# A change to a kernel

A Trainium2 kernel in raw Bass. Each change is traced through the code before it is run; then its result is given, and at the end why.

## The inputs

From the reference program:

~~~python
kernel_name = 'mk_gnn_resnorm_d2_gnn_r8_460da1'
~~~

The reference program's inputs, by name, type and shape:

~~~text
x: float32 [12500, 64]
src: int32 [400000]
dst: int32 [400000]
edge_attr_3: float32 [400000, 3]
L0_gnn_g: float32 [64, 192]
L0_gnn_mu: float32 [3, 3]
L0_gnn_sigma: float32 [3, 3]
L0_gnn_root_w: float32 [64, 64]
L0_gnn_bias: float32 [64]
L1_gnn_W_self1: float32 [64, 64]
L1_gnn_W_neigh1: float32 [64, 64]
L1_gnn_b1: float32 [64]
L1_gnn_W_self2: float32 [64, 64]
L1_gnn_W_neigh2: float32 [64, 64]
L1_gnn_b2: float32 [64]
~~~

## The kernel

This version passes the check below. Parts that the changes do not touch are left out, as marked.

~~~python
from contextlib import ExitStack
import concourse.bass as bass
from concourse import mybir
F32 = mybir.dt.float32
I32 = mybir.dt.int32
I16 = mybir.dt.int16
F16 = mybir.dt.float16
BF16 = mybir.dt.bfloat16
ALU = mybir.AluOpType
ACT = mybir.ActivationFunctionType
AX_X = mybir.AxisListType.X
P = 128
D = 64
K = 3
A = 3
TN = 125
LN_EPS = 1e-5
SIGMA_EPS = 1e-14
def gnn_kernel(nc, x, src, dst, attr, g, mu, sigma, root_w, bias, w_self1, w_neigh1, b1,
               w_self2, w_neigh2, b2, out):
    N = x.shape[0]
    E = src.shape[0]
    NT = N // TN
    NB = E // P
    CH = 125
    BC = NB // CH
    SB = 5
    NS = BC // SB
# ... lines 29 to 56 stand in the diff
        def sb(name, shape, dt=F32):
            return ctx.enter_context(nc.sbuf_tensor(name, shape, dt))
        def ps(name, shape):
            return ctx.enter_context(nc.psum_tensor(name, shape, F32))
        def sem(name):
            return ctx.enter_context(nc.semaphore(name))
        src_col = sb("src_col", [P, NB], I16)
        dst_col = sb("dst_col", [P, NB], I16)
        w_now = sb("w_now", [P, 2, K, BC])
        key_col = sb("key_col", [P, PB + PAD])
# ... lines 67 to 99 stand in the diff
        t_nat = [wide[0:CH, j * BC * P:(j + 1) * BC * P] for j in range(3)]
# ... lines 101 to 122 stand in the diff
        bias_t = sb("bias_t", [P, 3, D])
# ... lines 124 to 131 stand in the diff
        ptr = [[ps(f"ptr{s}{h}", [P, 512]) for h in range(2)] for s in range(2)]
        pout = [ps(f"pout{s}", [P, 512]) for s in range(2)]
        s_load = sem("s_load")
        s_src = sem("s_src")
        s_attr = sem("s_attr")
        s_const = sem("s_const")
        s_pre = sem("s_pre")
        s_sq = sem("s_sq")
        s_wexp = sem("s_wexp")
        s_nat = [sem(f"s_nat{f}") for f in range(7)]
        s_wdram = sem("s_wdram")
        s_first = sem("s_first")
# ... lines 144 to 158 stand in the diff
        s_wt = sem("s_wt")
        s_wp = sem("s_wp")
        s_tab = sem("s_tab")
        s_v = sem("s_v")
        s_table = sem("s_table")
        common = ("idx", "gath0", "gath1", "gfree", "local", "oh", "ohused", "added")
        sage = ("done", "a0", "a1", "afree0", "afree1", "dense", "split", "splitv")
        passes = [{k: sem(f"s{p}_{k}") for k in common + more} for p, more in enumerate((
            ("wg", "w0", "w1", "done"), sage, sage, (), ()))]
        common = ("catv", "tr", "eva", "mm", "z", "fin")
        epis = [{k: sem(f"e{p}_{k}") for k in common + more} for p, more in enumerate((
            ("x0", "x1", "evv", "keep", "finv", "fina"), ("cata",), ("cata", "finv", "fina")))]
        s_out = sem("s_out")
        s_tick = sem("s_tick")
        s_tickv = sem("s_tickv")
        block = ctx.enter_context(nc.Block())
        FIELDS = 7
        EV = [(k, min(4, BC - k)) for k in range(0, BC, 4)]
# ... lines 177 to 183 stand in the diff
                body(i * 2, 0, i)
                body(i * 2 + 1, 1, i)
                if after:
                    after()
            if n % 2:
                body(n - 1, 0, n // 2)
        def counter(eng, name):
            r = eng.alloc_register(name)
            eng.reg_mov(r, 0)
            return r
        def within(v, lo, hi, why):
            return nc.s_assert_within(v, lo, hi, skip_runtime_bounds_check_because=why)
        def number(eng, j, lo, hi):
            return eng.value_load(num_i[0:1, j:j + 1], min_val=lo, max_val=hi)
        T_N, Q2, Q3, BAD = range(4)
# ... lines 199 to 205 left out
        def epilogue_act(act, n):
            e = epis[n]
            last = 2 * D if n == 0 else 0
            def group(c, s, i):
# ... lines 210 to 226 left out
            if n != 1:
# ... lines 228 to 230 left out
                act.activation(stat[0:TN, 2, :], stat[0:TN, 1, :], ACT.Sqrt, bias=eps_t[0:TN, :],
                               scale=1.0 / D).then_inc(e["fina"], 1)
        def epilogue_dve(dve, n, link):
# ... lines 234 to 239 left out
            def group(c, s, i):
# ... lines 241 to 263 left out
            if n == 0:
                dve.wait_ge(e["keep"], NG + 2)
                nc.vector.tensor_tensor(a, a, b, ALU.add).then_inc(e["finv"], 1)
                dve.wait_ge(e["fina"], 1)
                link(nc.vector.tensor_tensor(a, b, c, ALU.add))
            else:
                link(nc.vector.tensor_tensor(a, a, b, ALU.add))
                dve.sem_inc(e["finv"], 1)
            link(nc.vector.tensor_reduce(stat[0:TN, 0, :], a, AX_X, ALU.add))
            link(nc.vector.tensor_scalar(stat[0:TN, 0, :], stat[0:TN, 0, :], 1.0 / D, None, ALU.mult))
            nc.vector.tensor_tensor(a, a, stat[0:TN, 0, :, None].broadcast_to([TN, NT, D]), ALU.subtract).then_inc(e["finv"], 1)
            dve.wait_ge(e["fina"], 2 if n == 0 else 1)
            dve.wait_ge(e["finv"], 2)
            nc.vector.tensor_reduce(stat[0:TN, 1, :], b, AX_X, ALU.add).then_inc(e["finv"], 1)
            dve.wait_ge(e["fina"], 3 if n == 0 else 2)
# ... lines 279 to 285 stand in the diff
                with sp.Fori(0, n, 1) as t:
                    for h in range(2):
                        sp.wait_ge(m[f"afree{h}"], t + 1)
# ... lines 289 to 291 left out
        def split_act(act, n):
# ... lines 293 to 296 left out
            act.sem_inc(m["split"], 1)
            for k in range(K):
                if k:
                    act.wait_ge(m["splitv"], k)
                act.copy(split[0:TN, :, k, :], feat if k == 0 else rest).then_inc(m["split"], 1)
        def split_dve(n, link):
# ... lines 303 to 309 left out
            e.wait_ge(m["split"], K + 1)
        @block.sync
        def _(sp):
            nat = lambda a: a.rearrange("(q e) -> q e", q=CH)
            sp.dma_start(dst_nat.bitcast(I32), nat(dst)).then_inc(s_load, 16)
            sp.dma_start(attr_nat.rearrange("p e a -> p (e a)"),
                         attr.rearrange("(q e) a -> q (e a)", q=CH)).then_inc(s_attr, 16)
            sp.dma_start(src_nat.bitcast(I32), nat(src)).then_inc(s_src, 16)
# ... lines 318 to 322 left out
                sp.dma_start(t[0:D, :], a).then_inc(s_wt, 16)
                sp.dma_start(t[D:P, :], b).then_inc(s_wt, 16)
            sp.wait_ge(s_evv, (len(evs) + 1) // 2)
# ... lines 326 to 335 stand in the diff
                sp.dma_start(w_now[:, s], w_dram[:, :, bass.ds(c * BC, BC)]).then_inc(passes[0][f"w{s}"], 16)
            pairs(sp, CH, load_w)
            xg = x.rearrange("(t p) d -> p t d", p=TN)
            e = epis[0]
            def load_x(c, s, i):
                sp.wait_ge(e["tr"], c + 1)
                sp.wait_ge(e["keep"], c + 1)
                sp.dma_start(cat[0:TN, s, :, 3 * D:4 * D],
                             xg[:, bass.ds(c * GT, GT), :]).then_inc(e[f"x{s}"], 16)
            pairs(sp, NG, load_x)
            sp.wait_ge(epis[0]["fin"], 1)
            sp.dma_start(table1.rearrange("(t p) d -> p t d", p=TN), acc[0:TN, :, 0:D]).then_inc(s_table, 16)
            load_counts(sp, passes[1])
            sp.wait_ge(epis[1]["fin"], 1)
            sp.dma_start(table2.rearrange("(t p) d -> p t d", p=TN), acc[0:TN, :, 2 * D:3 * D]).then_inc(s_table, 16)
            load_counts(sp, passes[2])
            sp.wait_ge(epis[2]["fin"], 1)
            sp.dma_start(out.rearrange("(t p) d -> p t d", p=TN), acc[0:TN, :, 0:D]).then_inc(s_out, 16)
            sp.wait_ge(s_out, 16)
        @block.gpsimd
        def _(pool):
            nc.gpsimd.iota(iota[:], pattern=[[1, P]], base=0, channel_multiplier=0,
                           allow_small_or_imprecise_dtypes=True).then_inc(s_const, 1)
            nc.gpsimd.iota(pidx[:], pattern=[[1, 1]], base=0, channel_multiplier=1,
                           allow_small_or_imprecise_dtypes=True).then_inc(s_const, 1)
            nc.gpsimd.iota(tile_base[:], pattern=[[TN, NT]], base=0, channel_multiplier=0,
# ... lines 362 to 368 stand in the diff
                    pool.wait_ge(m["gfree"], c + 1)
                    pool.sem_inc(s_tick, 1)
                    nc.gpsimd.tensor_copy(idx[:, s, :], src_col[:, bass.ds((c + first) * BC, BC)]).then_inc(m["idx"], 1)
                    pool.wait_ge(m["idx"], c + 1)
                    pool.sem_inc(s_tick, 1)
# ... lines 374 to 386 left out
        def _(act):
# ... lines 388 to 393 left out
            for j in range(K * A):
                if j:
                    act.wait_ge(s_sq, 2 * j)
                act.activation(sq_nat, attr_nat[:, :, j % A], ACT.Square,
                               bias=consts[0:CH, 0, j:j + 1]).then_inc(s_sq, 1)
            act.wait_ge(s_sq, 2 * K * A)
            for k in range(K):
                act.activation(w_nat[:, k, :], w_nat[:, k, :], ACT.Exp).then_inc(s_nat[4 + k], 1)
            for n, (f, k, m) in enumerate(evs):
                if n % 2:
                    evacuate(act, n, f, k, m, s_eva)
# ... lines 405 to 431 stand in the diff
                    split_act(act, n)
        @block.tensor
        def _(pe):
# ... lines 435 to 441 stand in the diff
            for n, (f, k, m) in enumerate(evs):
                if k == 0:
                    pe.wait_ge(s_nat[f], 1)
                if n >= 4:
                    pe.wait_ge(s_eva if n % 2 else s_evv, (n - 4) // 2 + 1)
                for j in range(m):
                    nq = nats[f].shape[0]
                    t = pe.transpose(banks[n % 4][:, j * nq:(j + 1) * nq],
                                     nats[f][:, (k + j) * P:(k + j + 1) * P], ident[0:nq, 0:nq])
# ... lines 451 to 465 stand in the diff
                def chunk(c, s, i):
                    many = pe.value_load(win_tab[0:1, 1, bass.ds(c + first, 1)], min_val=1, max_val=NT)
                    with pe.Fori(0, many, 1):
                        w = within(pe.snap(windows), 0, NT * CH, "windows so far")
                        if n:
                            pe.wait_ge(m[f"gath{s}"], 16 * BC * (i + 1))
                        pe.wait_ge(m["added"], within(pe.snap(adds), 0, NT * CH, "sums so far") + 1)
                        for t in range(NS):
                            if n == 0:
                                pe.wait_ge(m["wg"], c * NS + t + 1)
                            pe.wait_ge(m["oh"], w * NS + t + 1)
                            for b in range(SB):
                                moving = wgath[:, t * SB + b, :] if n == 0 else gath[:, s, t * SB + b, :]
                                mm = pe.matmul(sums[0:TN, 0:width], onehot[:, t, b, 0:TN], moving,
                                               start=(t == 0 and b == 0), stop=(t == NS - 1 and b == SB - 1))
# ... lines 481 to 507 stand in the diff
                    q3 = number(pe, Q3, 1, NT // LP + 2)
                    tiles = number(pe, T_N, 0, MOST)
                    with pe.Fori(0, q3, 1):
                        t = within(pe.snap(tile_no), 0, NT, "tiles so far")
                        with pe.If(t < tiles):
                            pe.wait_ge(m["split"], 4)
                            pe.wait_ge(m["added"], within(pe.snap(adds), 0, NT * CH, "sums so far") + 1)
                            for h in range(2):
                                pe.wait_ge(m[f"a{h}"], t * 16 + 16)
                                for q in range(HALF * h, HALF * h + HALF):
                                    mm = pe.matmul(cells[:, 0:K * D], tile_a[0:TN, q, :], split[0:TN, q, :, :],
                                                   start=(q == 0), stop=(q == SQ - 1))
                                mm.then_inc(m[f"afree{h}"], 1)
                            pe.reg_add(adds, adds, 1)
# ... lines 522 to 537 stand in the diff
                def group(c, s, i):
                    if n:
# ... lines 540 to 559 left out
        def _(dve):
            chain = [0]
            def link(ins):
                chain[0] += 1
                ins.then_inc(s_v, 1)
                dve.wait_ge(s_v, chain[0])
# ... lines 566 to 568 left out
            link(nc.vector.tensor_scalar(consts[:, 0, :], musig[:, 0, :], -1.0, None, ALU.mult))
            link(nc.vector.tensor_tensor(consts[:, 1, :], musig[:, 1, :], musig[:, 1, :], ALU.mult))
            dve.wait_ge(s_const, 3)
# ... lines 572 to 579 stand in the diff
            nc.vector.tensor_copy(src_nat, src_nat.bitcast(I32)).then_inc(s_nat[0], 1)
            d0, d1, d2 = (t[0:PC] for t in t_nat)
            whole = d1.bitcast(I16)[:, 0:BC * P]
# ... lines 583 to 596 left out
            for f in (2, 3):
                dve.sem_inc(s_nat[f], 1)
            for j in range(K * A):
                k, a = divmod(j, A)
                dve.wait_ge(s_sq, 2 * j + 1)
                if a == 0:
                    nc.vector.tensor_scalar(w_nat[:, k, :], sq_nat, consts[0:CH, 3, j:j + 1], None,
                                            ALU.mult).then_inc(s_sq, 1)
                else:
                    nc.vector.scalar_tensor_tensor(w_nat[:, k, :], sq_nat, consts[0:CH, 3, j:j + 1],
                                                   w_nat[:, k, :], ALU.mult, ALU.add).then_inc(s_sq, 1)
# ... lines 608 to 618 stand in the diff
                link(nc.vector.tensor_scalar(unused, first_dst, group_first[0:TN, j:j + 1], None, ALU.is_lt,
# ... lines 620 to 629 stand in the diff
            link(nc.vector.tensor_scalar(sq_t[0:CH], span[0:CH], 1.0 / TN, None, ALU.mult))
            link(nc.vector.tensor_copy(spi[0:CH], sq_t[0:CH]))
            link(nc.vector.tensor_copy(sq_t[0:CH], spi[0:CH]))
# ... lines 633 to 640 left out
            nc.vector.tensor_scalar(win[0:CH, 1:2], win[0:CH, 1:2], 1.0, None, ALU.add).then_inc(s_wp, 1)
            for n, (f, k, m) in enumerate(evs):
                if n % 2 == 0:
# ... lines 644 to 713 stand in the diff
                dve.sem_inc(m["gfree"], 2)
                dve.sem_inc(m["added"], 1)
                def chunk(c, s, i):
                    tile0 = dve.value_load(win_tab[0:1, 0, bass.ds(c + first, 1)], min_val=0, max_val=NT - 1)
                    many = dve.value_load(win_tab[0:1, 1, bass.ds(c + first, 1)], min_val=1, max_val=NT)
                    if n == 0:
                        dve.wait_ge(m[f"w{s}"], 16 * (i + 1))
                        dve.wait_ge(m[f"gath{s}"], 16 * BC * (i + 1))
                        for t in range(NS):
                            sl = slice(t * SB, (t + 1) * SB)
                            w = w_now[:, s, :, sl].rearrange("p k b -> p b k")
                            nc.vector.tensor_tensor(
                                wgath[:, sl, 0:K * D].rearrange("p b (k d) -> p b k d", k=K),
                                gath[:, s, sl, :][:, :, None, :].broadcast_to([P, SB, K, D]),
                                w[:, :, :, None].broadcast_to([P, SB, K, D]), ALU.mult).then_inc(m["wg"], 1)
                        dve.wait_ge(m["wg"], c * NS + NS)
                        dve.sem_inc(m["gfree"], 1)
                    with dve.Fori(0, many, 1) as w:
                        k = within(dve.snap(windows), 0, NT * CH, "windows so far")
                        tile = within(tile0 + w, 0, NT - 1, "tile0 + many <= NT")
                        nc.vector.tensor_scalar(local[:], dst_col[:, bass.ds((c + first) * BC, BC)],
                                                tile_base[:, bass.ds(tile, 1)], None,
                                                ALU.subtract).then_inc(m["local"], 1)
                        dve.wait_ge(m["local"], k + 1)
                        for t in range(NS):
                            nc.vector.tensor_tensor(
                                onehot[:, t, :, 0:TN],
                                iota[:, None, 0:TN].broadcast_to([P, SB, TN]),
                                local[:, t * SB:(t + 1) * SB, None].broadcast_to([P, SB, TN]),
                                ALU.is_equal).then_inc(m["oh"], 1)
                        dve.wait_ge(m["ohused"], k * NS + NS)
                        dve.wait_ge(m["added"], within(dve.snap(adds), 0, NT * CH, "sums so far") + 1)
                        a = acc[0:TN, bass.ds(tile, 1), lo:lo + width].rearrange("p t d -> p (t d)")
                        nc.vector.tensor_tensor(a, sums[0:TN, 0:width], a, ALU.add).then_inc(m["added"], 1)
                        dve.reg_add(windows, windows, 1)
                        dve.reg_add(adds, adds, 1)
# ... lines 750 to 756 stand in the diff
                m = passes[n]
                def dense_adds():
                    q3 = number(dve, Q3, 1, NT // LP + 2)
                    tiles = number(dve, T_N, 0, MOST)
                    with dve.Fori(0, q3, 1):
                        t = within(dve.snap(tile_no), 0, NT, "tiles so far")
                        with dve.If(t < tiles):
                            tile = within(t, 0, NT - 1, "below tiles")
                            dve.wait_ge(m["afree1"], t + 2)
                            dve.wait_ge(m["added"], within(dve.snap(adds), 0, NT * CH, "sums so far") + 1)
                            nc.vector.tensor_reduce(dense_sum[0:TN, :],
                                                    cells[0:TN, 0:K * D].rearrange("p (k d) -> p d k", k=K),
                                                    AX_X, ALU.add).then_inc(m["dense"], 1)
                            dve.wait_ge(m["dense"], t + 1)
                            a = acc[0:TN, bass.ds(tile, 1), D:2 * D].rearrange("p t d -> p (t d)")
                            nc.vector.tensor_tensor(a, a, dense_sum[0:TN, :], ALU.add).then_inc(m["added"], 1)
# ... lines 773 to 778 left out
                else:
                    split_dve(n, link)
                    link(nc.vector.memset(acc[0:TN, :, D:2 * D], 0.0))
                    for h in range(2):
                        dve.sem_inc(m[f"afree{h}"], 1)
# ... lines 784 to 802 stand in the diff
def kernel(**inputs):
    import numpy as np
# ... lines 805 to 817 left out
~~~

## The check

Each version is built for the chip and then run in the instruction-level simulator with its race detector on. The run must end, and the outputs must be finite and agree with the reference within bounds. A version can fail by a data race, a semaphore race, a deadlock, NaN or inf, wrong values, a read of memory that it has not written, or a refusal by the build. The simulator fills memory that was never written with NaN and refuses most reads of bytes that still belong to an earlier tile.

## Change 1, to the kernel above

~~~diff
--- before.py
+++ after.py
@@ -29,28 +29,30 @@
     GT = 4
     NG = NT // GT
     assert NT * TN == N and NB * P == E and CH * BC == NB and NS * SB == BC and NG * GT == NT
-    PC = 50
+    PC = 61
     PB = PC * BC
     PAD = 3
     GN = 5
     TG = TN // GN
-    PAIRS = CH // 2
     GP = 21
     NGT = TN * GP
     SQ = N // TN
     CW = SQ * GN
     KEY = 512
-    EXACT = 2048
-    SAFE = EXACT // (2 * P)
+    GB = 3
+    GI = 5
+    SLOTS = 3
     HALF = SQ // 2
-    MOST = 60
-    STORED = MOST + -(-2 * PAIRS // TG)
+    MOST = 58
+    STORED = MOST + -(-CH * GI // TG)
     LP = (CH - PC) // 2
-    assert CW <= KEY and NGT >= PAIRS * (TG * NT // PAIRS + 2) and (LP + 1) * 2 > CH - PC
+    Q2_MAX = -(-MOST * TG // (GI * CH))
+    assert CW <= KEY and NGT >= CH * GI * Q2_MAX and (LP + 1) * 2 > CH - PC and TG % GI == 0
+    assert GI * GB % SLOTS == 0
     AW = K * D + 1
     table1 = nc.dram_tensor("table_x1", [N, D], F32).ap()
     w_dram = nc.dram_tensor("edge_weights", [P, K, NB], F32).ap()
-    group_dram = nc.dram_tensor("group_table", [2, NGT], I32).ap()
+    group_dram = nc.dram_tensor("group_table", [NGT], I32).ap()
     counts = nc.dram_tensor("counts", [STORED, TN, SQ, P], F16).ap()
     table2 = nc.dram_tensor("table_h", [N, D], F32).ap()
     with ExitStack() as ctx:
@@ -67,33 +69,41 @@
         sp_col = sb("sp_col", [P, PB + PAD])
         acc = sb("acc", [P, NT, AW])
         gath = sb("gath", [P, 2, BC, D])
-        wide = sb("wide", [P, SQ * K * D // 2])
+        TILE = SQ * P // 2
+        wide = sb("wide", [P, BC * AW + 2 * TILE + 1])
+        stored = wide[:, BC * AW + 1:BC * AW + 1 + 2 * TILE].bitcast(F16) \
+            .rearrange("p (j s d) -> p j s d", j=2, s=SQ)
+        tile_a = stored[:, 1]
         wgath = wide[:, 0:BC * AW].rearrange("p (b a) -> p b a", b=BC)
         w_col = wide[:, 0:K * NB].rearrange("p (k b) -> p k b", k=K)
-        split = wide[:].bitcast(BF16).rearrange("p (s k d) -> p s k d", s=SQ, k=K)
-        tile_a = sb("tile_a", [P, SQ, P], F16)
-        cell_oh = sb("cell_oh", [P, 2, KEY], F16)
-        sp_oh = sb("sp_oh", [P, 2, P], F16)
-        iota_h = sb("iota_h", [P, KEY], F16)
-        zero_h = sb("zero_h", [P, P], F16)
-        key_base = sb("key_base", [P, 1])
+        split = wide[:, 0:SQ * K * D // 2].bitcast(BF16).rearrange("p (s k d) -> p s k d", s=SQ, k=K)
+        cell_oh = sb("cell_oh", [P, SLOTS, CW], F16)
+        small = cell_oh[:].rearrange("p n c -> p (n c)")[:, 0:2 * (5 * NT + D)].bitcast(F32)
+        stat = small[:, 0:4 * NT].rearrange("p (j t) -> p j t", j=4)
+        rcount = small[:, 4 * NT:5 * NT]
+        dense_sum = small[:, 5 * NT:5 * NT + D]
+        sp_oh = sb("sp_oh", [P, GI, GB, TN], F16)
+        iota_h = sb("iota_h", [P, CW], F16)
+        key_base = sb("key_base", [P, GI])
+        key_rel = sb("key_rel", [P, GI, GB])
+        one_col = sb("one_col", [P, 1])
         group_first = sb("group_first", [P, GP + 1])
         below = sb("below", [P, GP + 1])
-        gtab = sb("gtab", [P, 3, GP])
-        gtab_i = sb("gtab_i", [P, 2, GP], I32)
-        cell_max = sb("cell_max", [P, 2])
-        bad_col = sb("bad_col", [P, 1])
-        row = sb("row", [1, 3, P])
+        gtab = sb("gtab", [P, GP])
+        gtab_i = sb("gtab_i", [P, GP], I32)
+        bad_col = sb("bad_col", [P, 2])
         num = sb("num", [1, 8])
         num_i = sb("num_i", [1, 8], I32)
-        dense_sum = sb("dense_sum", [P, D])
         onehot = sb("onehot", [P, NS, SB, P])
+        flat_oh = onehot[:].rearrange("p n b c -> p (n b c)")
+        row = flat_oh[0:1, 0:4 * P].rearrange("o (j c) -> o j c", j=4)
+        steps = flat_oh[0:1, 4 * P:5 * P]
         idx = sb("idx", [P, 2, BC], I32)
         local = sb("local", [P, BC])
         acc_flat = acc[:].rearrange("p t a -> p (t a)")
         attr_nat = acc_flat[0:CH, 0:A * BC * P].rearrange("p (e a) -> p e a", a=A)
         w_nat = acc_flat[0:CH, A * BC * P:2 * A * BC * P].rearrange("p (k e) -> p k e", k=K)
-        ab = tile_a[:].rearrange("p s d -> p (s d)").bitcast(F32)
+        ab = wide[:, BC * AW + 1 + TILE:BC * AW + 1 + 2 * TILE]
         dst_nat = ab[0:CH, 0:BC * P]
         src_nat = ab[0:CH, BC * P:2 * BC * P]
         sq_nat = onehot[:].rearrange("p n b c -> p (n b c)")[0:CH, 0:BC * P]
@@ -101,22 +111,20 @@
         gflat = gath[:].rearrange("p s b d -> p (s b d)")
         first_dst = gflat[0:TN, 0:PB]
         unused = gflat[0:TN, BC * P // 2:BC * P // 2 + PB]
-        group_tab = acc[TN:TN + 1].rearrange("o t a -> o (t a)")[:, 0:2 * NGT].bitcast(I32) \
-            .rearrange("o (j g) -> o j g", j=2)
+        group_tab = acc[TN:TN + 1].rearrange("o t a -> o (t a)")[:, 0:NGT].bitcast(I32)
         assert 2 * A * BC * P <= NT * AW and PB <= BC * P // 2
         musig = sb("musig", [P, 2, K * A])
         consts = sb("consts", [P, 4, K * A])
         iota = sb("iota", [P, P])
         pidx = sb("pidx", [P, 1])
         ident = sb("ident", [P, P])
-        later = sb("later", [P, P])
         tile_base = sb("tile_base", [P, NT])
         span = sb("span", [P, 2])
         spi = sb("spi", [P, 2], I32)
         sq_t = sb("sq_t", [P, 2])
         fix = sb("fix", [P, 2])
         win = sb("win", [P, 2])
-        win_tab = sb("win_tab", [1, 3, P], I32)
+        win_tab = sb("win_tab", [1, 2, P], I32)
         cat = wide[:, 0:2 * GT * 2 * P].rearrange("p (s t c) -> p s t c", s=2, t=GT)
         catT = onehot[:].rearrange("p n b c -> p (n b c)")[:, 0:4 * GT * TN] \
             .rearrange("p (s h t q) -> p s h t q", s=2, h=2, t=GT)
@@ -124,8 +132,6 @@
         w0 = sb("w0", [P, 2, D])
         w1 = sb("w1", [P, D])
         w2 = sb("w2", [P, D])
-        rcount = sb("rcount", [P, NT])
-        stat = sb("stat", [P, 4, NT])
         eps_t = sb("eps_t", [P, 1])
         sums = ps("sums", [P, 512])
         cells = ps("cells", [P, 512])
@@ -144,15 +150,15 @@
         s_gdram = sem("s_gdram")
         s_gtab = sem("s_gtab")
         s_base = sem("s_base")
-        s_cready = sem("s_cready")
+        s_rel = sem("s_rel")
+        s_cell = sem("s_cell")
+        s_abs = sem("s_abs")
+        s_sp = sem("s_sp")
+        s_stored = sem("s_stored")
         s_cused = sem("s_cused")
-        s_cells = sem("s_cells")
         s_evac = sem("s_evac")
         s_aout = sem("s_aout")
-        s_cmax = sem("s_cmax")
         s_start = sem("s_start")
-        s_flag = sem("s_flag")
-        s_high = sem("s_high")
         s_tr = sem("s_tr")
         s_evv = sem("s_evv")
         s_eva = sem("s_eva")
@@ -177,7 +183,9 @@
         evs = [(f, k, m) for f in range(FIELDS) for k, m in EV]
         nats = [src_nat, dst_nat, t_nat[2][0:PC], t_nat[0][0:PC]] + [w_nat[:, k, :] for k in range(K)]
         cols = [src_col[:], dst_col[:], key_col[:, 0:PB], sp_col[:, 0:PB]] + [w_col[:, k, :] for k in range(K)]
-        firsts = [pout[0], pout[1], cells]
+        firsts = [pout[0], pout[1], cells, sums]
+        FB = 512 // PC
+        group_cells = [cells, pout[0], pout[1], ptr[0][0], ptr[0][1]]
         banks = [ptr[0][0], ptr[0][1], ptr[1][0], ptr[1][1]]
         def pairs(eng, n, body, after=None):
             with eng.Fori(0, n // 2, 1) as i:
@@ -279,7 +287,7 @@
             link(nc.vector.reciprocal(stat[0:TN, 3, :], stat[0:TN, 2, :]))
             nc.vector.tensor_tensor(a, a, stat[0:TN, 3, :, None].broadcast_to([TN, NT, D]), ALU.mult).then_inc(e["fin"], 1)
         def load_counts(sp, m):
-            sp.wait_ge(s_flag, 2)
+            sp.wait_ge(s_tab, 1)
             with sp.If(number(sp, BAD, 0, 1) < 1):
                 sp.wait_ge(m["split"], 1)
                 n = number(sp, T_N, 1, MOST)
@@ -326,10 +334,9 @@
             sp.wait_ge(s_eva, len(evs) // 2)
             sp.dma_start(w_dram, w_col).then_inc(s_wdram, 16)
             sp.wait_ge(s_gtab, 1)
-            for j in range(2):
-                sp.dma_start(group_dram[j].rearrange("(q g) -> q g", q=TN), gtab_i[0:TN, j, :]).then_inc(s_gdram, 16)
-            sp.wait_ge(s_gdram, 32)
-            sp.dma_start(group_tab, group_dram.rearrange("(o j) g -> o j g", o=1)).then_inc(s_gdram, 16)
+            sp.dma_start(group_dram.rearrange("(q g) -> q g", q=TN), gtab_i[0:TN, :]).then_inc(s_gdram, 16)
+            sp.wait_ge(s_gdram, 16)
+            sp.dma_start(group_tab, group_dram.rearrange("(o g) -> o g", o=1)).then_inc(s_gdram, 16)
             sp.wait_ge(s_wdram, 16)
             def load_w(c, s, i):
                 sp.wait_ge(passes[0]["gfree"], c + 1)
@@ -362,7 +369,7 @@
                            allow_small_or_imprecise_dtypes=True).then_inc(s_const, 1)
             nc.gpsimd.iota(group_first[0:TN, :], pattern=[[GN, GP + 1]], base=0, channel_multiplier=GN * GP,
                            allow_small_or_imprecise_dtypes=True).then_inc(s_const, 1)
-            nc.gpsimd.iota(iota_h[:], pattern=[[1, KEY]], base=0, channel_multiplier=0,
+            nc.gpsimd.iota(iota_h[:], pattern=[[1, CW]], base=0, channel_multiplier=0,
                            allow_small_or_imprecise_dtypes=True).then_inc(s_const, 1)
             def gather_chunks(m, n, first, many):
                 def gather(c, s, i):
@@ -405,27 +412,52 @@
             act.wait_ge(s_evv, (len(evs) + 1) // 2)
             act.wait_ge(s_eva, len(evs) // 2)
             act.wait_ge(s_start, 1)
-            column, tile_no, group_no = (counter(act, x) for x in ("column", "tile_no", "group_no"))
+            act.wait_ge(s_gdram, 32)
+            column, tile_no, half, group_no = (
+                counter(act, x) for x in ("column", "tile_no", "half", "group_no"))
+            first_block = [act.alloc_register(f"act_first{u}") for u in range(GI)]
             def store_groups():
-                q2 = number(act, Q2, 1, NGT // PAIRS)
+                q2 = number(act, Q2, 1, Q2_MAX)
                 with act.Fori(0, q2, 1):
-                    g = within(act.snap(group_no), 0, NGT, "as many groups as PAIRS * q2")
-                    j = within(act.snap(column), 0, TN - GN, "cleared at the end of a tile")
-                    act.wait_ge(s_cells, g + 1)
-                    act.copy(tile_a[0:TN, :, bass.ds(j, GN)],
-                             cells[0:TN, 0:CW].rearrange("p (s j) -> p s j", j=GN)).then_inc(s_evac, 1)
-                    act.reg_add(group_no, group_no, 1)
-                    act.reg_add(column, column, GN)
-                    with act.If(j >= TN - GN):
+                    g = within(act.snap(group_no), 0, NGT - GI, "GI * CH * q2 groups")
+                    j = within(act.snap(column), 0, TN - GI * GN, "cleared at the end of a tile")
+                    s = within(act.snap(half), 0, 1, "0 and 1 in turn")
+                    act.reg_load(first_block, group_tab[0:1, bass.ds(g, GI)])
+                    def source_one_hots(u):
+                        b = within(act.snap(first_block[u]), 0, PB - 1, "a block")
+                        act.wait_ge(s_cused, (g + u) * GB + GB)
+                        for i in range(GB):
+                            act.activation(sp_oh[:, u, i, :], iota_h[:, 0:TN], ACT.Abs,
+                                           bias=sp_col[:, bass.ds(b + i, 1)], scale=-1.0).then_inc(s_abs, 1)
+                        act.wait_ge(s_abs, (g + u) * GB + GB)
+                        act.activation(sp_oh[:, u], sp_oh[:, u], ACT.Relu, bias=one_col[:],
+                                       scale=-1.0).then_inc(s_sp, 1)
+                    def evacuate_cells(u):
+                        act.wait_ge(s_cused, (g + u) * GB + GB + GI * GB)
+                        act.copy(stored[0:TN, bass.ds(s, 1), :, bass.ds(j + u * GN, GN)]
+                                 .rearrange("p o s j -> p (o s) j"),
+                                 group_cells[u][0:TN, 0:CW].rearrange("p (s j) -> p s j", j=GN)).then_inc(s_evac, 1)
+                    source_one_hots(0)
+                    act.wait_ge(s_aout, within(act.snap(tile_no), 0, STORED - 1, "tiles begun") * 16 + 16)
+                    for u in range(1, GI):
+                        source_one_hots(u)
+                        evacuate_cells(u - 1)
+                    evacuate_cells(GI - 1)
+                    act.reg_add(group_no, group_no, GI)
+                    act.reg_add(column, column, GI * GN)
+                    with act.If(j >= TN - GI * GN):
                         t = within(act.snap(tile_no), 0, STORED - 1, "as many tiles as groups / TG")
-                        act.wait_ge(s_evac, g + 2)
+                        act.wait_ge(s_evac, g + 2 * GI)
                         act.dma_start(counts[bass.ds(t, 1)].rearrange("o p s d -> (o p) s d"),
-                                      tile_a[0:TN]).then_inc(s_aout, 16)
-                        act.wait_ge(s_aout, t * 16 + 16)
+                                      stored[0:TN, bass.ds(s, 1)].rearrange("p o s d -> p (o s) d")).then_inc(s_aout, 16)
                         act.reg_mov(column, 0)
                         act.reg_add(tile_no, tile_no, 1)
-            with act.Fori(0, PAIRS, 1):
+                        act.reg_mov(half, 1 - s)
+            with act.Fori(0, CH, 1):
                 store_groups()
+            act.wait_ge(s_evac, within(act.snap(group_no), 0, NGT, "groups so far") + GI)
+            act.wait_ge(s_aout, within(act.snap(tile_no), 0, STORED, "tiles so far") * 16 + 32)
+            act.sem_inc(s_stored, 1)
             for n in range(3):
                 epilogue_act(act, n)
                 if n < 2:
@@ -435,7 +467,7 @@
             pe.wait_ge(s_v, 4)
             pe.wait_ge(s_nat[1], 1)
             for k in range(BC):
-                t = pe.matmul(firsts[k // 10][0:TN, k % 10 * PC:(k % 10 + 1) * PC],
+                t = pe.matmul(firsts[k // FB][0:TN, k % FB * PC:(k % FB + 1) * PC],
                               dst_nat[0:PC, k * P:k * P + 1].broadcast_to([PC, TN]), ident[0:PC, 0:PC],
                               start=True, stop=True)
             t.then_inc(s_first, 1)
@@ -451,15 +483,16 @@
                 t.then_inc(s_tr, 1)
             pe.wait_ge(s_wp, 1)
             for o, c, r in ((sums[0:1, 0:P], win[0:CH, 0:1], ident), (sums[0:1, P:2 * P], win[0:CH, 1:2], ident),
-                            (sums[0:1, 2 * P:3 * P], win[0:CH, 1:2], later), (sums[0:1, 3 * P:4 * P], sq_t[0:CH, 1:2], ident),
+                            (sums[0:1, 2 * P:3 * P], sq_t[0:CH, 1:2], ident),
                             (cells[0:1, 0:P], span[0:CH, 0:1], ident), (cells[0:1, P:2 * P], span[0:CH, 1:2], ident),
-                            (cells[0:1, 2 * P:3 * P], bad_col[0:CH, :], ident)):
+                            (cells[0:1, 2 * P:3 * P], bad_col[0:CH, 0:1], ident),
+                            (cells[0:1, 3 * P:4 * P], bad_col[0:CH, 1:2], ident)):
                 t = pe.matmul(o[:, 0:CH], c, r[0:CH, 0:CH], start=True, stop=True)
             t.then_inc(s_wp, 1)
             pe.wait_ge(s_tab, 1)
-            windows, adds, pair_no, group_no, tile_no = (
-                counter(pe, x) for x in ("pe_windows", "pe_adds", "pe_pairs", "pe_groups", "pe_tiles"))
-            def sum_chunks(m, n, first, number_of, after=None):
+            windows, adds, group_no, tile_no = (
+                counter(pe, x) for x in ("pe_windows", "pe_adds", "pe_groups", "pe_tiles"))
+            def sum_chunks(m, n, first, number_of, after_chunk=None, after_pair=None):
                 width = AW if n == 0 else D
                 pe.reg_mov(windows, 0)
                 pe.reg_mov(adds, 0)
@@ -481,27 +514,24 @@
                             mm.then_inc(m["ohused"], 1)
                         pe.reg_add(windows, windows, 1)
                         pe.reg_add(adds, adds, 1)
-                pairs(pe, number_of, chunk, after)
-            pe.wait_ge(s_gdram, 48)
+                    if after_chunk:
+                        after_chunk()
+                pairs(pe, number_of, chunk, after_pair)
+            pe.wait_ge(s_gdram, 32)
             pe.wait_ge(s_start, 1)
             def count_groups():
-                q2 = number(pe, Q2, 1, NGT // PAIRS)
+                q2 = number(pe, Q2, 1, Q2_MAX)
                 with pe.Fori(0, q2, 1):
-                    g = within(pe.snap(group_no), 0, NGT - 1, "as many groups as PAIRS * q2")
-                    n2 = pe.value_load(group_tab[0:1, 1, bass.ds(g, 1)], min_val=1, max_val=PB)
-                    pe.wait_ge(s_evac, g + 1)
-                    pe.wait_ge(s_cready, within(pe.snap(pair_no), 0, PB + NGT, "pairs so far") * 4 + 2)
-                    pe.matmul(cells[0:TN, 0:CW], zero_h[:, 0:TN], iota_h[:, 0:CW], start=True, stop=False)
-                    with pe.Fori(0, n2, 1):
-                        k = within(pe.snap(pair_no), 0, PB + NGT, "pairs so far")
-                        for u in range(2):
-                            pe.wait_ge(s_cready, k * 4 + 2 * u + 2)
-                            pe.matmul(cells[0:TN, 0:CW], sp_oh[:, u, 0:TN], cell_oh[:, u, 0:CW],
-                                      start=False, stop=False).then_inc(s_cused, 1)
-                        pe.reg_add(pair_no, pair_no, 1)
-                    pe.matmul(cells[0:TN, 0:CW], zero_h[:, 0:TN], iota_h[:, 0:CW],
-                              start=False, stop=True).then_inc(s_cells, 1)
-                    pe.reg_add(group_no, group_no, 1)
+                    g = within(pe.snap(group_no), 0, NGT - GI, "GI * CH * q2 groups")
+                    for u in range(GI):
+                        pe.wait_ge(s_evac, g + u + 1)
+                        pe.wait_ge(s_sp, g + u + 1)
+                        for i in range(GB):
+                            n = u * GB + i
+                            pe.wait_ge(s_cell, g * GB + n + 2)
+                            pe.matmul(group_cells[u][0:TN, 0:CW], sp_oh[:, u, i, :], cell_oh[:, n % SLOTS, :],
+                                      start=(i == 0), stop=(i == GB - 1)).then_inc(s_cused, 1)
+                    pe.reg_add(group_no, group_no, GI)
             for n in range(3):
                 m = passes[n]
                 def dense_tiles():
@@ -522,16 +552,12 @@
                             pe.reg_add(tile_no, tile_no, 1)
                 if n == 0:
                     sum_chunks(m, n, 0, CH, count_groups)
-                    pe.wait_ge(m["done"], 1)
-                    pe.wait_ge(s_evac, within(pe.snap(group_no), 0, NGT, "groups so far") + 1)
-                    pe.matmul(cells[0:1, 0:TN], cell_max[0:TN, 0:1], ident[0:TN, 0:TN],
-                              start=True, stop=True).then_inc(s_high, 1)
+                    pe.wait_ge(s_stored, 1)
                 else:
-                    pe.wait_ge(s_flag, 2)
                     with pe.If(number(pe, BAD, 0, 1) > 0):
                         sum_chunks(passes[2 + n], n, 0, PC)
                     pe.reg_mov(tile_no, 0)
-                    sum_chunks(m, n, PC, CH - PC, dense_tiles)
+                    sum_chunks(m, n, PC, CH - PC, None, dense_tiles)
                 e = epis[n]
                 pe.wait_ge(s_wt, 16 * 11)
                 weights = [[w0[:, 0, :], w0[:, 1, :]], [w1[:]], [w2[:]]][n]
@@ -572,8 +598,7 @@
             nc.vector.tensor_scalar(consts[:, 2, :], consts[:, 1, :], SIGMA_EPS, -2.0, ALU.add, ALU.mult)
             nc.vector.memset(eps_t[:], LN_EPS)
             link(nc.vector.tensor_scalar(ident[:], iota[:], pidx[:, 0:1], None, ALU.is_equal))
-            nc.vector.reciprocal(consts[:, 3, :], consts[:, 2, :])
-            link(nc.vector.tensor_scalar(later[:], iota[:], pidx[:, 0:1], None, ALU.is_gt))
+            link(nc.vector.reciprocal(consts[:, 3, :], consts[:, 2, :]))
             dve.wait_ge(s_load, 16)
             nc.vector.tensor_copy(dst_nat, dst_nat.bitcast(I32)).then_inc(s_nat[1], 1)
             dve.wait_ge(s_src, 16)
@@ -608,11 +633,11 @@
             dve.wait_ge(s_sq, 2 * K * A)
             fall = sq_nat[:, 0:BC * P - 1]
             link(nc.vector.tensor_tensor(fall, dst_nat[:, 0:BC * P - 1], dst_nat[:, 1:BC * P], ALU.is_gt))
-            link(nc.vector.tensor_reduce(bad_col[0:CH], fall, AX_X, ALU.max))
+            link(nc.vector.tensor_reduce(bad_col[0:CH, 0:1], fall, AX_X, ALU.max))
             dve.wait_ge(s_first, 1)
-            for j in range(0, BC, 10):
-                c = min(10, BC - j) * PC
-                nc.vector.tensor_copy(first_dst[:, j * PC:j * PC + c], firsts[j // 10][0:TN, 0:c])
+            for j in range(0, BC, FB):
+                c = min(FB, BC - j) * PC
+                nc.vector.tensor_copy(first_dst[:, j * PC:j * PC + c], firsts[j // FB][0:TN, 0:c])
             dve.wait_ge(s_const, 5)
             link(nc.vector.memset(gtab[:], 0.0))
             for j in range(GP + 1):
@@ -620,10 +645,9 @@
                                              ALU.add, accum_out=below[0:TN, j:j + 1]))
             link(nc.vector.tensor_scalar(below[0:TN, :], below[0:TN, :], -1.0, 0.0, ALU.add, ALU.max))
             lo_b, hi_b = below[0:TN, 0:GP], below[0:TN, 1:GP + 1]
-            link(nc.vector.tensor_tensor(gtab[0:TN, 1, :], hi_b, lo_b, ALU.subtract))
-            link(nc.vector.tensor_scalar(gtab[0:TN, 1, :], gtab[0:TN, 1, :], 0.5, 1.1, ALU.mult, ALU.add))
-            link(nc.vector.tensor_copy(gtab_i[0:TN, 0, :], lo_b))
-            nc.vector.tensor_copy(gtab_i[0:TN, 1, :], gtab[0:TN, 1, :]).then_inc(s_gtab, 1)
+            link(nc.vector.tensor_tensor(gtab[0:TN, :], hi_b, lo_b, ALU.subtract))
+            link(nc.vector.tensor_reduce(bad_col[0:TN, 1:2], gtab[0:TN, :], AX_X, ALU.max))
+            nc.vector.tensor_copy(gtab_i[0:TN, :], lo_b).then_inc(s_gtab, 1)
             dve.wait_ge(s_nat[1], 1)
             nc.vector.tensor_reduce(span[0:CH, 0:1], dst_nat, AX_X, ALU.min)
             link(nc.vector.tensor_reduce(span[0:CH, 1:2], dst_nat, AX_X, ALU.max))
@@ -644,70 +668,71 @@
                     evacuate(dve, n, f, k, m, s_evv)
             dve.wait_ge(s_wp, 2)
             link(nc.vector.tensor_copy(win_tab[0:1, :, 0:CH],
-                                       sums[0:1, 0:3 * P].rearrange("o (j c) -> o j c", j=3)[:, :, 0:CH]))
+                                       sums[0:1, 0:2 * P].rearrange("o (j c) -> o j c", j=2)[:, :, 0:CH]))
             link(nc.vector.tensor_copy(row[0:1, :, 0:CH],
-                                       cells[0:1, 0:3 * P].rearrange("o (j c) -> o j c", j=3)[:, :, 0:CH]))
-            link(nc.vector.tensor_reduce(num[0:1, 4:5], sums[0:1, 3 * P:3 * P + PC], AX_X, ALU.max))
+                                       cells[0:1, 0:4 * P].rearrange("o (j c) -> o j c", j=4)[:, :, 0:CH]))
+            link(nc.vector.tensor_reduce(num[0:1, 4:5], sums[0:1, 2 * P:2 * P + PC], AX_X, ALU.max))
             link(nc.vector.tensor_scalar(num[0:1, 0:1], num[0:1, 4:5], 1.0, None, ALU.add))
             link(nc.vector.tensor_scalar(num[0:1, 7:8], num[0:1, 0:1], float(MOST), None, ALU.is_gt))
             link(nc.vector.tensor_scalar(num[0:1, 0:1], num[0:1, 0:1], float(MOST), None, ALU.min))
-            link(nc.vector.tensor_scalar(num[0:1, 1:2], num[0:1, 0:1], float(TG) / PAIRS, 1.3, ALU.mult, ALU.add))
-            link(nc.vector.tensor_scalar(num[0:1, 2:3], num[0:1, 0:1], 1.0 / LP, 1.3, ALU.mult, ALU.add))
+            for k, per in ((1, GI * CH / TG), (2, float(LP))):
+                link(nc.vector.tensor_scalar(steps[:], iota[0:1, :], per, None, ALU.mult))
+                link(nc.vector.tensor_scalar(steps[:], steps[:], num[0:1, 0:1], None, ALU.is_lt,
+                                             ALU.add, accum_out=num[0:1, k:k + 1]))
             link(nc.vector.tensor_tensor(row[0:1, 0, 0:CH - 1], row[0:1, 1, 0:CH - 1], row[0:1, 0, 1:CH], ALU.is_gt))
             link(nc.vector.tensor_reduce(num[0:1, 5:6], row[0:1, 0, 0:CH - 1], AX_X, ALU.max))
             link(nc.vector.tensor_reduce(num[0:1, 6:7], row[0:1, 2, 0:CH], AX_X, ALU.max))
             link(nc.vector.tensor_tensor(num[0:1, 3:4], num[0:1, 5:6], num[0:1, 6:7], ALU.max))
             link(nc.vector.tensor_tensor(num[0:1, 3:4], num[0:1, 3:4], num[0:1, 7:8], ALU.max))
-            link(nc.vector.tensor_copy(num_i[0:1, 0:3], num[0:1, 0:3]))
-            nc.vector.tensor_copy(num_i[0:1, 3:4], num[0:1, 3:4]).then_inc(s_tab, 1)
+            link(nc.vector.tensor_reduce(num[0:1, 5:6], row[0:1, 3, 0:TN], AX_X, ALU.max))
+            link(nc.vector.scalar_tensor_tensor(num[0:1, 3:4], num[0:1, 5:6], float(GB - 1), num[0:1, 3:4],
+                                                ALU.is_gt, ALU.max))
+            link(nc.vector.tensor_scalar(num[0:1, 6:7], num[0:1, 3:4], -1.0, 1.0, ALU.mult, ALU.add))
+            link(nc.vector.tensor_tensor(num[0:1, 0:1], num[0:1, 0:1], num[0:1, 6:7], ALU.mult))
+            nc.vector.tensor_copy(num_i[0:1, 0:4], num[0:1, 0:4]).then_inc(s_tab, 1)
             dve.wait_ge(s_tab, 1)
             dve.wait_ge(s_evv, (len(evs) + 1) // 2)
             dve.wait_ge(s_eva, len(evs) // 2)
             nc.vector.memset(key_col[:, PB:PB + PAD], -1.0)
             nc.vector.memset(sp_col[:, PB:PB + PAD], 0.0)
-            nc.vector.memset(tile_a[:, :, TN:P], 0.0)
-            nc.vector.memset(zero_h[:], 0.0)
-            nc.vector.memset(key_base[:], 0.0)
-            link(nc.vector.memset(cell_max[:], 0.0))
+            nc.vector.memset(stored[:, 1, :, TN:P], 0.0)
+            nc.vector.memset(one_col[:], 1.0)
+            for u in range(GI):
+                nc.vector.memset(key_base[:, u:u + 1], float(u * KEY))
+            link(nc.vector.memset(stored[:, 0, :, TN:P], 0.0))
             dve.sem_inc(s_start, 1)
-            dve.sem_inc(s_evac, 1)
-            dve.sem_inc(s_cused, 2)
+            dve.sem_inc(s_evac, GI)
+            dve.sem_inc(s_cused, GI * GB)
+            dve.sem_inc(s_cell, 1)
             dve.sem_inc(s_base, 1)
-            dve.sem_inc(s_cmax, 1)
-            dve.wait_ge(s_gdram, 48)
+            dve.sem_inc(s_aout, 32)
+            dve.wait_ge(s_gdram, 32)
             dve.wait_ge(s_wdram, 16)
-            adds, windows, pair_no, group_no, tile_no, high_no = (
-                counter(dve, x) for x in ("adds", "windows", "pairs", "groups", "tiles", "high"))
+            adds, windows, group_no, bases, tile_no = (
+                counter(dve, x) for x in ("adds", "windows", "groups", "bases", "tiles"))
+            first_block = [dve.alloc_register(f"dve_first{u}") for u in range(GI)]
             def one_hots():
-                q2 = number(dve, Q2, 1, NGT // PAIRS)
-                with dve.Fori(0, q2, 1):
-                    g = within(dve.snap(group_no), 0, NGT - 1, "as many groups as PAIRS * q2")
-                    b0 = dve.value_load(group_tab[0:1, 0, bass.ds(g, 1)], min_val=0, max_val=PB - 1)
-                    n2 = dve.value_load(group_tab[0:1, 1, bass.ds(g, 1)], min_val=1, max_val=PB)
-                    with dve.Fori(0, n2, 1) as j:
-                        dve.wait_ge(s_base, g + 1)
-                        k = within(dve.snap(pair_no), 0, PB + NGT, "pairs so far")
-                        for u in range(2):
-                            b = within(b0 + j * 2 + u, 0, PB + PAD - 1, "the last block of a group, and two more")
-                            dve.wait_ge(s_cused, k * 2 + u + 1)
-                            nc.vector.tensor_scalar(sp_oh[:, u, 0:TN], iota_h[:, 0:TN], sp_col[:, bass.ds(b, 1)],
-                                                    None, ALU.is_equal).then_inc(s_cready, 1)
-                            nc.vector.tensor_scalar(cell_oh[:, u, 0:CW], iota_h[:, 0:CW], key_base[:],
-                                                    key_col[:, bass.ds(b, 1)], ALU.add, ALU.is_equal).then_inc(s_cready, 1)
-                        dve.reg_add(pair_no, pair_no, 1)
-                    with dve.If(n2 > SAFE):
-                        h = within(dve.snap(high_no), 0, NGT, "at most one to a group") * 2
-                        dve.wait_ge(s_evac, g + 2)
-                        dve.wait_ge(s_cmax, h + 1)
-                        nc.vector.tensor_reduce(cell_max[0:TN, 1:2], cells[0:TN, 0:CW], AX_X, ALU.max).then_inc(s_cmax, 1)
-                        dve.wait_ge(s_cmax, h + 2)
-                        nc.vector.tensor_tensor(cell_max[0:TN, 0:1], cell_max[0:TN, 0:1], cell_max[0:TN, 1:2],
-                                                ALU.max).then_inc(s_cmax, 1)
-                        dve.reg_add(high_no, high_no, 1)
-                    dve.wait_ge(s_cready, within(dve.snap(pair_no), 0, PB + NGT, "pairs so far") * 4)
-                    nc.vector.tensor_scalar(key_base[:], key_base[:], float(KEY), None, ALU.add).then_inc(s_base, 1)
-                    dve.reg_add(group_no, group_no, 1)
-            def add_chunks(m, n, first, number_of, after=None):
+                q2 = number(dve, Q2, 1, Q2_MAX)
+                with dve.Fori(0, q2, 1) as it:
+                    g = within(dve.snap(group_no), 0, NGT - GI, "GI * CH * q2 groups")
+                    dve.reg_load(first_block, group_tab[0:1, bass.ds(g, GI)])
+                    dve.wait_ge(s_cell, g * GB + 1)
+                    dve.wait_ge(s_base, within(dve.snap(bases), 0, NGT // GI, "times so far") + 1)
+                    for u in range(GI):
+                        b = within(dve.snap(first_block[u]), 0, PB - 1, "a block")
+                        nc.vector.tensor_scalar(key_rel[:, u, :], key_col[:, bass.ds(b, GB)], key_base[:, u:u + 1],
+                                                None, ALU.subtract).then_inc(s_rel, 1)
+                    dve.wait_ge(s_rel, g + GI)
+                    nc.vector.tensor_scalar(key_base[:], key_base[:], float(GI * KEY), None, ALU.add).then_inc(s_base, 1)
+                    for u in range(GI):
+                        for i in range(GB):
+                            n = u * GB + i
+                            dve.wait_ge(s_cused, g * GB + n + GI * GB - SLOTS + 1)
+                            nc.vector.tensor_scalar(cell_oh[:, n % SLOTS, :], iota_h[:], key_rel[:, u, i:i + 1],
+                                                    None, ALU.is_equal).then_inc(s_cell, 1)
+                    dve.reg_add(group_no, group_no, GI)
+                    dve.reg_add(bases, bases, 1)
+            def add_chunks(m, n, first, number_of, after_chunk=None, after_pair=None):
                 lo, width = (0, AW) if n == 0 else (D, D)
                 dve.reg_mov(windows, 0)
                 dve.reg_mov(adds, 0)
@@ -750,7 +775,9 @@
                     if n:
                         dve.wait_ge(m["ohused"], within(dve.snap(windows), 0, NT * CH, "windows so far") * NS)
                         dve.sem_inc(m["gfree"], 1)
-                pairs(dve, number_of, chunk, after)
+                    if after_chunk:
+                        after_chunk()
+                pairs(dve, number_of, chunk, after_pair)
                 dve.wait_ge(m["added"], within(dve.snap(adds), 0, NT * CH, "sums so far") + 1)
                 dve.sem_inc(s_tickv, 1)
             for n in range(3):
@@ -784,19 +811,10 @@
                     with dve.If(number(dve, BAD, 0, 1) > 0):
                         add_chunks(passes[2 + n], n, 0, PC)
                     dve.reg_mov(tile_no, 0)
-                    add_chunks(m, n, PC, CH - PC, dense_adds)
+                    add_chunks(m, n, PC, CH - PC, None, dense_adds)
                 dve.sem_inc(m["done"], 1)
                 if n == 0:
-                    dve.wait_ge(s_high, 1)
-                    link(nc.vector.tensor_reduce(num[0:1, 5:6], cells[0:1, 0:TN], AX_X, ALU.max))
-                    link(nc.vector.scalar_tensor_tensor(num[0:1, 3:4], num[0:1, 5:6], float(EXACT), num[0:1, 3:4],
-                                                        ALU.is_gt, ALU.max))
-                    link(nc.vector.tensor_scalar(num[0:1, 6:7], num[0:1, 3:4], -1.0, 1.0, ALU.mult, ALU.add))
-                    link(nc.vector.tensor_tensor(num[0:1, 0:1], num[0:1, 0:1], num[0:1, 6:7], ALU.mult))
-                    nc.vector.tensor_copy(num_i[0:1, 0:1], num[0:1, 0:1]).then_inc(s_flag, 1)
-                    dve.wait_ge(s_flag, 1)
-                    link(nc.vector.tensor_copy(num_i[0:1, 3:4], num[0:1, 3:4]))
-                    dve.sem_inc(s_flag, 1)
+                    dve.wait_ge(s_stored, 1)
                 epilogue_dve(dve, n, link)
 _INS = ["x", "src", "dst", "edge_attr_3", "L0_gnn_g", "L0_gnn_mu", "L0_gnn_sigma", "L0_gnn_root_w", "L0_gnn_bias",
         "L1_gnn_W_self1", "L1_gnn_W_neigh1", "L1_gnn_b1", "L1_gnn_W_self2", "L1_gnn_W_neigh2", "L1_gnn_b2"]
~~~

### Trace

1. The hunks in order.
- Constants: PC 50→61, MOST 60→58, GB=3, GI=5, SLOTS=3. `group_dram` shrinks to one row.
- SBUF: `wide` becomes BC*AW+2*TILE+1 words, and it now holds `stored` (two count tiles), `tile_a` = `stored[:, 1]` and `ab`. `small` lies in `cell_oh`; `row` and `steps` lie in `onehot`. `zero_h`, `later` and `cell_max` go.
- Semaphores: `s_rel`, `s_cell`, `s_abs`, `s_sp`, `s_stored` come; `s_cready`, `s_cells`, `s_cmax`, `s_flag`, `s_high` go.
- PSUM: `firsts` gains `sums`; `group_cells` uses five banks.
- SP: one group-table write; `load_counts` waits for `s_tab`.
- Pool: `iota_h` is CW wide.
- ACT: builds the source one-hots, evacuates five groups, and stores tiles in alternating halves.
- PE: `firsts` by FB, fewer number matmuls, fixed GB blocks per group, callback after each chunk.
- DVE: group table, numbers, memsets into `stored`, initial increments, new `one_hots`, and the end of pass 0.

2. Sizes. The assert `2 * A * BC * P <= NT * AW` with AW=193 and CW = 5*NT <= 512 bounds the shapes. Old `firsts` allowed BC up to 30 in three banks. The four banks of the new one suggest BC=25, which needs NT>=100, so NT=100. These figures are inferred: SQ=100, CW=500, NB=3125, NS=5. PB=61*25=1525. FB=512//61=8, so k=24 falls in bank 3, `sums`; four entries suffice. LP=(125-61)//2=32; (33)*2=66 > 64 holds. TG=25. Q2_MAX=ceil(58*25/625)=3. NGT=2625 >= 125*5*3=1875 holds. 15 % 3 = 0 holds.

3. SBUF space. `wide` is 4825+12800+1=17626 words, 70504 bytes. Adding acc 77200, gath 12800, onehot 12800, the two I16 columns 12500, key and sp columns 12224, w_now 600, cell_oh 3000, sp_oh 3750, iota_h 1000 gives 206378. Bias and weights add 1792, iota and ident 1024, tile_base 400, idx and local 300, win_tab 1024, musig and consts 216, group_first, below, gtab and gtab_i 344, and the rest about 300. The sum is near 211800, against about 208 KiB usable by the Trainium skill's SBUF page. It fits, narrowly, even with some hundreds of bytes of padding.

4. Views of `wide`, in words. `wgath` is [0,4825). `w_col` is `wide[:, 0:K * NB]` = [0,9375). `stored[:,0]` is [4826,11226) and `stored[:,1]` is [11226,17626). `split` is [0,9600). `ab` is [11226,17626) and holds two natural arrays of 3200 words each, exactly. So `split` clears `tile_a`, and `w_col` clears `ab`. But `w_col` overlaps `stored[:,0]` in [4826,9375). Before the change `tile_a` was its own tensor and shared nothing with `w_col`.

5. Who reads `w_col` late? SP does, with
`sp.wait_ge(s_eva, len(evs) // 2)` and
`sp.dma_start(w_dram, w_col).then_inc(s_wdram, 16)`.
It starts when the evacuations end, and it reads all 9375 words of each partition, 4.8 MB.

Who writes `stored[:,0]` first? DVE does:
`link(nc.vector.memset(stored[:, 0, :, TN:P], 0.0))`. For each s, it zeroes halfwords s*128+125 to s*128+127, which touch words 4826+64s+62 and +63. For s=0 these are 4888 and 4889; for s=35, 7128 and 7129; for s=70, 9368 and 9369. All are below 9375. For s=71 they are past it.

6. Is the memset ordered after that DMA? The last DVE waits ahead of it, the `link` waits apart, are `s_wp` 2, `s_tab` 1, `s_evv` and `s_eva`. `s_wp` comes from PE and DVE, `s_tab` from DVE, and `s_evv`/`s_eva` from evacuations that precede the DMA. None carries the completion of the store. `dve.wait_ge(s_gdram, 32)` and `dve.wait_ge(s_wdram, 16)` come after the memset and after `dve.sem_inc(s_start, 1)`. The `link` waits concern only `s_v`. So the write has nothing ordering it after the DMA's read of the same bytes. This is a write-after-read race on every schedule; values of field weights of k=1 and k=2 (words 4888 and up) could be zeroed before they reach `w_dram`. The DMA page says that only the full completion increment tells that a DMA has finished with its bytes.

7. Could the other memset race too? `stored[:, 1, :, TN:P]` starts at 11288, over `ab` only. `dst_nat` and `src_nat` are read by transposes whose evacuations are awaited by `s_evv` and `s_eva`. That one closes.

8. ACT and the same bytes. ACT evacuates into `stored` after `act.wait_ge(s_cused, ...)`. The first count matmul needs `s_cell` of at least 2; DVE gives the second increment after its own `s_wdram` wait. That path closes.

9. Semaphore arithmetic of the groups. `s_cused` starts at 15. The first `cell_oh` write waits 0+0+15-3+1=13, n=3 waits 16, which the matmul of n=0 gives. PE's first matmul waits `s_cell` 2, with 1 initial. ACT's `source_one_hots(0)` waits 3, and `evacuate_cells(0)` waits 18 = 15+3. `s_evac` starts at 5, so PE in the next round at g=5 waits 6. `s_rel` reaches g+5. No cycle: ACT produces u=1 before evacuating u=0, and PE needs only the earlier rounds' evacuations.

10. Count stores. `s_aout` starts at 32. At tile t ACT waits t*16+16, meaning DMA t-2 done. DMAs t-2 and t-1 may both be in flight on this one semaphore: at t=2 the wait is 48, with 32 initial and up to 32 from two DMAs. The DMA page warns that increments of the later DMA can fill such a wait before the earlier one is complete. So half 0 may be overwritten while DMA 0 still reads it. This is a second, later fault, possible rather than certain; how finely the increments arrive in the simulator is unknown.

11. Remaining overlays. `small` needs 2*(500+64)=1128 halfwords of the 1500 in `cell_oh`. DVE reaches it after `s_stored`, which ACT raises after all `s_evac`, hence after all count matmuls. `row` and `steps` are written after the linked reads of `sq_nat` on the same engine. `one_col`, `key_base` and `key_rel` have writers before their readers (`s_start`, `link`, `s_rel`). These close.

12. Weighing. The memset of `stored[:, 0, :, TN:P]` against the `w_dram` store is met first and is unordered on every schedule. The `s_aout` ambiguity comes later. No build refusal or deadlock was found. The forecast is a data race on the `w_col` bytes of `wide`.

Verdict before the run: it fails with a data race (chance of passing: 6 in 100).

### Result

The version failed with a data race.

~~~text
RaceCondition: Single-core race (core 0)
WRITE(wide) without proper synchronization with prior op READ(wide) that updates s_wdram to 16, but this WRITE only waited on s_wdram >= 0. The prior op is SDMA packets on HWDGE queue of SP (qSPDynamicHW) engines 0,1,2,3,4,5,6,7,8,9,10,11,12,13,14,15 (#11 on engine 0).
Prior Instruction I-65 :  SP DMACopy wait:S[s_eva]>=24 out=[dt.float32@edge_weights_set:[[9375, 128], [1, 9375]]] in=[dt.float32@wide_set:[[17626, 128], [1, 9375]]] queue=qSPDynamicHW mode=Copy oob_is_err=True cce_op=AluOpType.bypass single_packet=False ant_dge_precooked=True  update:S[s_wdram]+=16
Current Instruction I-4385 : DVE Memset out=[dt.float16@wide_set+9777:[[35252, 128], [128, 100], [1, 3]]] mode=Const constant=0  update:S[s_v]++1
~~~

## Trying a fix

Steps 5 and 6 found it: Prior I-65 reads 9375 words; Current I-4385 writes fp16 offset 9777, having waited for s_wdram 0, not 16. The wait must precede that memset. Step 10's `s_aout` slip also needs mending: each store must wait for the previous one's completion.

~~~diff
--- before.py
+++ after.py
@@ -449,4 +449,5 @@
                         t = within(act.snap(tile_no), 0, STORED - 1, "as many tiles as groups / TG")
                         act.wait_ge(s_evac, g + 2 * GI)
+                        act.wait_ge(s_aout, t * 16 + 32)
                         act.dma_start(counts[bass.ds(t, 1)].rearrange("o p s d -> (o p) s d"),
                                       stored[0:TN, bass.ds(s, 1)].rearrange("p o s d -> p (o s) d")).then_inc(s_aout, 16)
@@ -696,4 +697,5 @@
             nc.vector.memset(key_col[:, PB:PB + PAD], -1.0)
             nc.vector.memset(sp_col[:, PB:PB + PAD], 0.0)
+            dve.wait_ge(s_wdram, 16)
             nc.vector.memset(stored[:, 1, :, TN:P], 0.0)
             nc.vector.memset(one_col[:], 1.0)
@@ -708,5 +710,4 @@
             dve.sem_inc(s_aout, 32)
             dve.wait_ge(s_gdram, 32)
-            dve.wait_ge(s_wdram, 16)
             adds, windows, group_no, bases, tile_no = (
                 counter(dve, x) for x in ("adds", "windows", "groups", "bases", "tiles"))
~~~

SP issues the `w_dram` store without needing `s_start`, so the earlier DVE wait adds no cycle. Before store t, `s_aout` holds 32 plus 16 for each of t earlier stores, so `t * 16 + 32` is reachable and leaves one store in flight. The later wait for `t * 16 + 16` then counts only completed stores. No memory is added. Left-out lines and the new overlays may still hide a further fault. Chance of passing: 77 in 100.

The patched version passed the check.

The pass confirms the moved `s_wdram` wait, with the count loop and its stores now run to the end; the patched version was not run on a chip. That wait cures the reported fault. The store wait closes the `s_aout` ambiguity, but no run tested it alone. It gives up the overlap of two count stores, which one semaphore per half could keep; so a store need not wait for the previous one, as the try says it must. Both memsets of the padding of `stored` now wait for the `w_dram` store, although only the one of `stored[:, 0]` shares bytes with `w_col`.

## Why change 1 failed

The deciding rule, which the DMA page of the Trainium skill supports, is that a rewrite of a DMA's source by a compute instruction must be ordered after that DMA's full completion. Before the change `tile_a` was a tensor of its own, so the `s_wdram` wait could stand after the memset of its padding.

The rule for `s_aout`: an increment that a wait did not count is safe only when it is ordered after the wait or after the increments counted. Store t-1 was ordered after neither.

A chip could be harmed too: DVE may zero edge weights that the store has not yet read, and pass 0 loads them from `w_dram`. That is not run.

The trace in hindsight. The forecast was right. Steps 4 to 6 decided it, and the message bears them out. One detail of step 1 is false: it lists fewer number matmuls on PE, but there are seven before the change (four into `sums`, three into `cells`) and seven after it (three and four). The forecast does not rest on it. Step 2 inferred BC=25 and NT=100; the message's 9375, 17626 and count 100 agree with them. The first run stopped before the loop of step 10, so it does not settle whether the check would have refused the two stores sharing `s_aout`. The patched version has one store in flight at a time, so its pass does not settle it either.

To carry over. When a buffer moves into a shared tensor, compute its word range against every other view of that tensor, and check that every write by a compute instruction, even a small padding memset, is ordered after the full completion of any earlier DMA that reads the bytes it overwrites.
